# A change to a kernel

A Trainium2 kernel in raw Bass. Each change is traced through the code before it is run; then its result is given, and at the end why.

## The inputs

The reference program's inputs, by name, type and shape:

~~~text
x: float32 [4, 512, 512]
ctx_1024: float32 [4, 512, 256]
L0_xattn_Wq: float32 [128, 256]
L0_xattn_bq: float32 [128]
L0_xattn_Wk: float32 [128, 256]
L0_xattn_bk: float32 [128]
L0_ffn_w1: float32 [2048, 512]
L0_ffn_b1: float32 [2048]
L0_ffn_w2: float32 [512, 2048]
L0_ffn_b2: float32 [512]
~~~

## The kernel

This version passes the check below.

~~~python
from contextlib import ExitStack
import concourse.bass as bass
from concourse import mybir
from concourse.alu_op_type import AluOpType as ALU
ACT = mybir.ActivationFunctionType
AX = mybir.AxisListType
F32 = mybir.dt.float32
F16 = mybir.dt.float16
BF16 = mybir.dt.bfloat16
U8 = mybir.dt.uint8
I32 = mybir.dt.int32
U32 = mybir.dt.uint32
LN_SCALE = 2.0 ** 10
PROB_SCALE = 2.0 ** 15
HIDDEN_TOP = 2.0 ** 14
LN_EPS = 1e-5
QUANT_EPS = 1e-8
WARM_UP = 10
ROUND = 1.5 * 2.0 ** 23
def xattn_ffn(nc, x, ctx_in, Wq, bq, Wk, bk, w1, b1, w2, b2, out):
    B, L, D = x.shape
    C = ctx_in.shape[2]
    H = Wq.shape[0]
    F = w1.shape[0]
    P = 128
    NT = L // P
    NC = C // P
    ND = D // P
    NF = F // P
    Q = 4
    R = P // Q
    NCH = 8
    WN = F * D // P
    CH = WN // NCH
    assert ctx_in.shape[1] == L and D == L and H == P and D == ND * P
    with ExitStack() as stack:
        def sb(name, shape, dt=F32):
            return stack.enter_context(nc.sbuf_tensor(name, shape, dt))
        def sem(name):
            return stack.enter_context(nc.semaphore(name))
        x_sb = sb("x_sb", [P, B, NT, D])
        w1_raw = sb("w1_raw", [P, F // R, P])
        w2_raw = sb("w2_raw", [P, D // R, F // Q])
        w1T = sb("w1T", [P, NF, ND // 2, P, 2], F16)
        x2T = sb("x2T", [P, 2, B, ND, L], F16)
        scratch = sb("scratch", [P, 2, NT, D])
        probs = scratch[:, 0]
        xn = scratch[:, 1]
        x2n = sb("x2n", [P, NT, ND // 2, P, 2])
        W_raw = x2n[:, 0:2].rearrange("p a b c s -> p a (b c s)")[:, :, 0:C]
        W_columns = W_raw.rearrange("p s (i k) -> p s k i", k=NC)
        ctx_sb = sb("ctx_sb", [P, L // R, C // Q])
        ctxT = sb("ctxT", [P, NC, L])
        qkT = sb("qkT", [P, 2, L])
        WT = sb("WT", [P, 2, NC, H])
        xnT = sb("xnT", [P, 2, ND, L], F16)
        probsT = sb("probsT", [P, 2, NT, L], F16)
        tern = sb("tern", [P, 2, CH], F16)
        abs_out = sb("abs_out", [P, CH], U8)
        x_out = sb("x_out", [P, D], U8)
        b2_sb = sb("b2_sb", [P, D])
        ident = sb("ident", [P, P])
        b1_rows = sb("b1_rows", [NF, P])
        b1_col = sb("b1_col", [P, NF])
        bqk = sb("bqk", [P, 2])
        h_scale = sb("h_scale", [P, NF])
        h_unscale = sb("h_unscale", [P, NF])
        bound = sb("bound", [P, NF])
        abs_sum = sb("abs_sum", [P, 2, NCH])
        abs_row = sb("abs_row", [P, 2])
        abs_all = sb("abs_all", [P, 2])
        scale = sb("scale", [P, 2])
        inv_scale = sb("inv_scale", [P, 2])
        stats = sb("stats", [P, NT, 6])
        mv = sb("mv", [P, NT, 2])
        var_eps = sb("var_eps", [P, NT])
        neg_mean = sb("neg_mean", [P, NT])
        xsum = sb("xsum", [P, NT])
        xsquare = sb("xsquare", [P, NT])
        rstd = sb("rstd", [P, NT])
        stats2 = sb("stats2", [P, NT, 6])
        mv2 = sb("mv2", [P, NT, 2])
        var_eps2 = sb("var_eps2", [P, NT])
        neg_mean2 = sb("neg_mean2", [P, NT])
        rstd2 = sb("rstd2", [P, NT])
        minus_half = sb("minus_half", [P, NT])
        row_max = sb("row_max", [P, NT])
        row_sum = sb("row_sum", [P, NT])
        row_inv = sb("row_inv", [P, NT])
        w1_flat = w1_raw[:].rearrange("p a b -> p (a b)")
        w2T = w1_flat[:, 0:WN // 2].bitcast(BF16).rearrange("p (k e) -> p k e", k=NF)
        gT_hi = w1_flat[:, WN // 2:WN].bitcast(F16).rearrange("p (k t) -> p k t", k=NF)
        gT_lo = scratch[:].rearrange("p a b c -> p (a b c)").bitcast(F16).rearrange("p (k t) -> p k t", k=NF)
        ps_t = [stack.enter_context(nc.psum_tensor(f"ps_t{i}", [P, L], F32)) for i in range(4)]
        ps_e = [stack.enter_context(nc.psum_tensor(f"ps_e{i}", [P, L], F32)) for i in range(4)]
        W_here, b1_here, bqk_here = sem("W_here"), sem("b1_here"), sem("bqk_here")
        ctx_here = sem("ctx_here")
        x_here = sem("x_here")
        w_here = [[sem(f"w{m + 1}_here{h}") for h in range(2)] for m in range(2)]
        b2_here, out_done = sem("b2_here"), sem("out_done")
        ident_zero, ident_done = sem("ident_zero"), sem("ident_done")
        neg_mean_done = sem("neg_mean_done")
        ln_step, rstd_done, xn_done = sem("ln_step"), sem("rstd_done"), sem("xn_done")
        ln2_step, rstd2_done, x2n_done = sem("ln2_step"), sem("rstd2_done"), sem("x2n_done")
        scaled, rounded = sem("scaled"), sem("rounded")
        probs_done = sem("probs_done")
        b2_added = sem("b2_added")
        abs_all_done = sem("abs_all_done")
        WT_ready, b1T_ready = sem("WT_ready"), sem("b1T_ready")
        ctxT_ready, qk_ready, scores_ready = sem("ctxT_ready"), sem("qk_ready"), sem("scores_ready")
        xnT_ready, probsT_ready, attn_ready = sem("xnT_ready"), sem("probsT_ready"), sem("attn_ready")
        x2T_ready, hidden_ready, y_ready = sem("x2T_ready"), sem("hidden_ready"), sem("y_ready")
        WT_done, qkT_done = sem("WT_done"), sem("qkT_done")
        exp_done, abs_done = sem("exp_done"), sem("abs_done")
        xsum_done, xsquare_done = sem("xsum_done"), sem("xsquare_done")
        probsT_hi_done, xnT_hi_done, x2T_hi_done = sem("probsT_hi_done"), sem("xnT_hi_done"), sem("x2T_hi_done")
        gelu_done, gT_hi_done = sem("gelu_done"), sem("gT_hi_done")
        stats_done, mv_done = sem("stats_done"), sem("mv_done")
        stats2_done, mv2_done = sem("stats2_done"), sem("mv2_done")
        max_done, inv_done, x2_done, y_done = sem("max_done"), sem("inv_done"), sem("x2_done"), sem("y_done")
        abs_row_done, scale_done, inv_scale_done = sem("abs_row_done"), sem("scale_done"), sem("inv_scale_done")
        tern_done, turned_done = sem("tern_done"), sem("turned_done")
        bound_step, h_scale_done, w2T_done = sem("bound_step"), sem("h_scale_done"), sem("w2T_done")
        b1_col_done = sem("b1_col_done")
        minus_half_done, zeros_done = sem("minus_half_done"), sem("zeros_done")
        bank_read = [sem(f"bank_read{j}") for j in range(4)]
        LAST = B - 1
        def n_xn(b):
            return 3 * b - 1 if b else 0
        def n_probs(b):
            return n_xn(b) + 1
        def n_x2(b):
            return n_probs(b + 1) + 1 if b < LAST else AFTER_A + GROUPS
        AFTER_A = n_probs(LAST) + 2
        GROUPS = NF // 4
        def n_hidden(b, g):
            first = isinstance(b, int) and b == 0
            return AFTER_A + g if first else AFTER_A + GROUPS * b + 1 + g
        BY_DVE = 2
        BY_ACT = 3
        W1_PLAN = [[[], [], [], [], []], [[], [], [], [], []], [[], [0, 1], [2], [], []], [[], [3, 4], [5], [6], [7]]]
        def chunk_views(m, c):
            if m == 0:
                src = w1_raw[:].rearrange("p (q k) e -> p q k e", q=Q)[:, :, 2 * c:2 * c + 2]
                dst = w1T[:, 2 * c:2 * c + 2].rearrange("p k h f s -> p (k h f s)").bitcast(U32).rearrange(
                    "p (k h q r) -> p q (k h) r", k=2, h=ND // 2, q=Q)
            else:
                src = w2_raw[:].rearrange("p e (k c) -> p e k c", c=R)[:, :, 2 * c:2 * c + 2]
                dst = w2T[:, 2 * c:2 * c + 2].rearrange("p k (e r) -> p e k r", r=R)
            return src, dst
        def whole_view(m, c):
            src, _ = chunk_views(m, c)
            return src.bitcast(F16 if m == 0 else BF16)[:, :, :, 0:src.shape[-1]]
        def chunk_shape(m, flat):
            if m == 0:
                return flat.rearrange("p (q k e) -> p q k e", q=Q, k=2)
            return flat.rearrange("p (e k c) -> p e k c", k=2, c=R)
        X2_AFTER = [1] * LAST + [NT - 2]
        x_tiles = x.rearrange("b (t p) d -> b p t d", p=P)
        ctx_view = ctx_in.rearrange("b (tb r) (q c) -> b q r tb c", r=R, q=Q)
        out_tiles = out.rearrange("b (t p) d -> b p t d", p=P)
        w_views = [w1.rearrange("(fb r) (q d) -> q r fb d", r=R, q=Q), w2.rearrange("(eb r) (q f) -> q r eb f", r=R, q=Q)]
        b1_view = b1.rearrange("(q k c) -> k q c", q=Q, k=NF)
        raws = [w1_raw, w2_raw]
        block = stack.enter_context(nc.Block())
        @block.sync
        def _(sp):
            def load_ctx(b):
                if b:
                    sp.wait_ge(ctxT_ready, b)
                for q in range(Q):
                    sp.dma_start(ctx_sb[q * R:(q + 1) * R], ctx_view[b, q]).then_inc(ctx_here, 16)
            def load_x(b):
                if b:
                    sp.wait_ge(x_here, 16 * b)
                sp.dma_start(x_sb[:, b], x_tiles[b]).then_inc(x_here, 16)
            def load_w(m, h):
                n = raws[m].shape[1] // 2
                for q in range(Q):
                    sp.dma_start(raws[m][q * R:(q + 1) * R, h * n:(h + 1) * n, :],
                                 w_views[m][q, :, h * n:(h + 1) * n, :]).then_inc(w_here[m][h], 16)
            load_ctx(0)
            load_x(0)
            sp.dma_start(bqk[:, 0:1], bq.rearrange("(p a) -> p a", a=1)).then_inc(bqk_here, 16)
            sp.dma_start(bqk[:, 1:2], bk.rearrange("(p a) -> p a", a=1)).then_inc(bqk_here, 16)
            load_ctx(1)
            load_x(1)
            load_w(0, 0)
            load_ctx(2)
            load_w(0, 1)
            load_x(2)
            load_ctx(3)
            load_x(3)
            load_w(1, 0)
            sp.dma_start(b2_sb[:], b2.rearrange("(a d) -> a d", a=1).to_broadcast([P, D])).then_inc(b2_here, 16)
            load_w(1, 1)
            with sp.Fori(0, B) as b:
                for t in range(NT):
                    sp.wait_ge(y_done, NT * b + t + 1)
                    sp.dma_start(out_tiles[b, :, t], x_sb[:, b, t]).then_inc(out_done, 16)
            sp.wait_ge(out_done, 16 * B * NT)
        @block.gpsimd
        def _(pool):
            def inverse_std(b, mv_t, ready, ve, nm, step_done, r, r_done):
                pool.wait_ge(ready, NT * b + NT)
                nc.gpsimd.tensor_scalar(ve[:], mv_t[:, :, 1], LN_EPS, None, ALU.add).then_inc(step_done, 1)
                nc.gpsimd.tensor_scalar(nm[:], mv_t[:, :, 0], -1.0, None, ALU.mult).then_inc(step_done, 1)
                pool.wait_ge(step_done, 2 * b + 2)
                nc.gpsimd.tensor_tensor(r[:], ve[:], minus_half[:], ALU.pow).then_inc(r_done, 1)
                pool.wait_ge(r_done, b + 1)
            def mean_of_sums(b):
                pool.wait_ge(xsum_done, NT * (b - BY_ACT + 1))
                nc.gpsimd.tensor_scalar(neg_mean[:], xsum[:], -1.0 / D, 1.0, ALU.mult, ALU.mult).then_inc(neg_mean_done, 1)
            def inverse_std_of_sums(b):
                n = b - BY_ACT
                pool.wait_ge(xsquare_done, NT * (n + 1))
                nc.gpsimd.tensor_scalar(var_eps[:], xsquare[:], 1.0 / D, LN_EPS, ALU.mult, ALU.add).then_inc(ln_step, 1)
                pool.wait_ge(ln_step, 2 * BY_ACT + n + 1)
                nc.gpsimd.tensor_tensor(rstd[:], var_eps[:], minus_half[:], ALU.pow).then_inc(rstd_done, 1)
                pool.wait_ge(rstd_done, b + 1)
            def layernorm(b):
                if b < BY_ACT:
                    inverse_std(b, mv, mv_done, var_eps, neg_mean, ln_step, rstd, rstd_done)
                else:
                    inverse_std_of_sums(b)
                if b:
                    pool.wait_ge(xnT_ready, ND * b)
                for t in range(NT if b else BY_DVE):
                    nc.gpsimd.tensor_scalar(xn[:, t], x_sb[:, b, t], neg_mean[:, t:t + 1], rstd[:, t:t + 1],
                                            ALU.add, ALU.mult).then_inc(xn_done, 1)
            def layernorm2(b):
                inverse_std(b, mv2, mv2_done, var_eps2, neg_mean2, ln2_step, rstd2, rstd2_done)
                if b:
                    pool.wait_ge(x2T_ready, ND * b)
                else:
                    pool.wait_ge(WT_ready, 1)
                for t in range(NT):
                    nc.gpsimd.tensor_scalar(x2n[:, t].rearrange("p h (q c) s -> p q h (c s)", q=Q),
                                            x_sb[:, b, t].rearrange("p (q h c) -> p q h c", q=Q, h=ND // 2),
                                            neg_mean2[:, t:t + 1], rstd2[:, t:t + 1],
                                            ALU.add, ALU.mult).then_inc(x2n_done, 1)
            def normalise_probs(b):
                for t in range(NT):
                    pool.wait_ge(inv_done, NT * b + t + 1)
                    nc.gpsimd.tensor_scalar(probs[:, t], probs[:, t], row_inv[:, t:t + 1], PROB_SCALE,
                                            ALU.mult, ALU.mult).then_inc(probs_done, 1)
            def add_b2(b):
                if b == 0:
                    pool.wait_ge(b2_here, 16)
                for t in range(NT):
                    pool.wait_ge(x2n_done, NT * b + t + 1)
                    nc.gpsimd.tensor_tensor(x_sb[:, b, t], x_sb[:, b, t], b2_sb[:], ALU.add).then_inc(b2_added, 1)
            def weight_total(m):
                pool.wait_ge(abs_row_done, m + 1)
                nc.gpsimd.partition_all_reduce(abs_all[:, m:m + 1], abs_row[:, m:m + 1], P,
                                               bass.bass_isa.ReduceOp.add).then_inc(abs_all_done, 1)
            def round_weights(m, chunks):
                pool.wait_ge(inv_scale_done, m + 1)
                for c in chunks:
                    src, _ = chunk_views(m, c)
                    nc.gpsimd.tensor_scalar(src, src, inv_scale[:, m:m + 1], ROUND, ALU.mult,
                                            ALU.add).then_inc(scaled, 1)
                    pool.wait_ge(scaled, NCH * m + c + 1)
                    nc.gpsimd.tensor_scalar(whole_view(m, c), src, -ROUND, 1.0, ALU.add,
                                            ALU.mult).then_inc(rounded, 1)
            def unscale(c):
                pool.wait_ge(turned_done, NCH + c + 1)
                for k in (2 * c, 2 * c + 1):
                    nc.gpsimd.tensor_scalar(w2T[:, k], w2T[:, k], h_unscale[:, k:k + 1], 1.0,
                                            ALU.mult, ALU.mult).then_inc(w2T_done, 1)
            nc.gpsimd.memset(ident[:], 0.0).then_inc(ident_zero, 1)
            pool.wait_ge(ident_zero, 1)
            nc.gpsimd.affine_select(out=ident[:], in_=ident[:], compare_op=ALU.not_equal, fill=1.0, base=0,
                                    pattern=[[-1, P]], channel_multiplier=1).then_inc(ident_done, 1)
            pool.wait_ge(minus_half_done, 1)
            layernorm(0)
            normalise_probs(0)
            for b in range(B):
                if BY_ACT <= b + 1 < B:
                    mean_of_sums(b + 1)
                if b < LAST:
                    normalise_probs(b + 1)
                if b == 1:
                    weight_total(0)
                if b < LAST:
                    layernorm(b + 1)
                if b == 1:
                    round_weights(0, (0, 1, 2, 3))
                elif b == 2:
                    round_weights(0, (4, 5, 6, 7))
                elif b == LAST:
                    weight_total(1)
                    round_weights(1, range(NCH))
                layernorm2(b)
            for c in range(NCH):
                unscale(c)
            for b in range(B):
                add_b2(b)
        @block.tensor
        def _(pe):
            def project(b, e_free):
                pe.wait_ge(ctxT_ready, b + 1)
                for s in range(2):
                    e_free(s)
                    for k in range(NC):
                        mm = nc.tensor.matmul(ps_e[s][:], WT[:, s, k], ctxT[:, k], start=(k == 0), stop=(k == NC - 1))
                    mm.then_inc(qk_ready, 1)
            def scores(b, e_free):
                pe.wait_ge(qkT_done, 2 * b + 2)
                for t in range(NT):
                    if t >= 2:
                        e_free(t)
                    nc.tensor.matmul(ps_e[t][:], qkT[:, 0, t * P:(t + 1) * P], qkT[:, 1], start=True,
                                     stop=True).then_inc(scores_ready, 1)
            def turn_probs(b):
                pe.wait_ge(probs_done, NT * b + NT)
                for j in range(NT):
                    pe.wait_ge(bank_read[j], n_probs(b))
                    for t in range(NT):
                        mm = nc.tensor.transpose(ps_t[j][:, t * P:(t + 1) * P], probs[:, t, j * P:(j + 1) * P], ident[:])
                    mm.then_inc(probsT_ready, 1)
            def turn_xn(b):
                pe.wait_ge(xn_done, NT * b + NT)
                for j in range(ND):
                    if b:
                        pe.wait_ge(bank_read[j], n_xn(b))
                    for t in range(NT):
                        mm = nc.tensor.transpose(ps_t[j][:, t * P:(t + 1) * P], xn[:, t, j * P:(j + 1) * P], ident[:])
                    mm.then_inc(xnT_ready, 1)
            def turn_x2n(b):
                pe.wait_ge(x2n_done, NT * b + NT)
                for j in range(ND):
                    pe.wait_ge(bank_read[j], n_x2(b))
                    for t in range(NT):
                        mm = nc.tensor.transpose(ps_t[j][:, t * P:(t + 1) * P], x2n[:, t, j // 2, :, j % 2], ident[:])
                    mm.then_inc(x2T_ready, 1)
            def attend(b, free, tiles=range(NT)):
                for t in tiles:
                    free(t)
                    for n, (u, v) in enumerate(((0, 0), (0, 1), (1, 0))):
                        for j in range(NT):
                            if t == 0 and n == 0:
                                if j == 0:
                                    pe.wait_ge(xnT_hi_done, ND * b + ND)
                                pe.wait_ge(probsT_hi_done, NT * b + j + 1)
                            if t == 0 and n == 1:
                                pe.wait_ge(bank_read[j], n_probs(b) + 1)
                            if t == 0 and n == 2:
                                pe.wait_ge(bank_read[j], n_xn(b) + 1)
                            mm = nc.tensor.matmul(ps_e[t][:], xnT[:, u, j, t * P:(t + 1) * P], probsT[:, v, j],
                                                  start=(n == 0 and j == 0), stop=(n == 2 and j == NT - 1))
                    mm.then_inc(attn_ready, 1)
            def step(b):
                def e_free(t):
                    if b:
                        pe.wait_ge(x2_done, NT * b - NT + t + 1)
                    else:
                        pe.wait_ge(exp_done, t + 1)
                turn_xn(b)
                if b < LAST:
                    project(b + 1, e_free)
                turn_probs(b)
                if b < LAST:
                    scores(b + 1, e_free)
                    def e_free(t):
                        pe.wait_ge(exp_done, NT * b + NT + t + 1)
                attend(b, e_free, range(X2_AFTER[b] + 1))
                if b > 0:
                    turn_x2n(b - 1)
                attend(b, e_free, range(X2_AFTER[b] + 1, NT))
            def hidden(b, g, first_weights=False):
                for t in range(4):
                    if first_weights and t % 2 == 0:
                        pe.wait_ge(turned_done, 2 * g + t // 2 + 1)
                    pe.wait_ge(bank_read[t], n_hidden(b, g))
                    for v in range(2):
                        for j in range(ND):
                            mm = nc.tensor.matmul(ps_t[t][:], w1T[:, g * 4 + t, j // 2, :, j % 2], x2T[:, v, b, j],
                                                  start=(v == 0 and j == 0), stop=(v == 1 and j == ND - 1))
                    mm.then_inc(hidden_ready, 1)
            def output(b, free, first_weights=False):
                for t in range(NT):
                    free(t)
                    for k in range(NF):
                        if t == 0 and first_weights:
                            pe.wait_ge(w2T_done, k + 1)
                        if t == 0:
                            pe.wait_ge(bank_read[k % 4], n_hidden(b, k // 4) + 1)
                        for part in (gT_hi, gT_lo):
                            mm = nc.tensor.matmul(ps_e[t][:], part[:, k, t * P:(t + 1) * P], w2T[:, k],
                                                  start=(k == 0 and part is gT_hi), stop=(k == NF - 1 and part is gT_lo))
                    mm.then_inc(y_ready, 1)
            pe.wait_ge(zeros_done, 1)
            for _ in range(WARM_UP):
                nc.tensor.matmul(ps_e[0][:], tern[:, 0, 0:P], tern[:, 0, 0:L], start=True, stop=True)
            pe.wait_ge(ident_done, 1)
            pe.wait_ge(W_here, 16 * 2)
            for s in range(2):
                for k in range(NC):
                    mm = nc.tensor.transpose(ps_e[2][:, (2 * s + k) * P:(2 * s + k + 1) * P],
                                             W_columns[:, s, k], ident[:])
            mm.then_inc(WT_ready, 1)
            pe.wait_ge(b1_here, 16)
            nc.tensor.transpose(ps_e[3][:, 0:NF], b1_rows[:], ident[0:NF, 0:NF]).then_inc(b1T_ready, 1)
            pe.wait_ge(WT_done, 1)
            project(0, lambda s: None)
            scores(0, lambda t: pe.wait_ge(b1_col_done, 1))
            for b in range(B):
                step(b)
            with pe.Fori(0, GROUPS) as g:
                hidden(0, g, first_weights=True)
            output(0, lambda t: pe.wait_ge(x2_done, NT * LAST + t + 1), first_weights=True)
            turn_x2n(LAST)
            with pe.Fori(1, B) as b:
                with pe.Fori(0, GROUPS) as g:
                    hidden(b, g)
                output(b, lambda t: pe.wait_ge(y_done, NT * b - NT + t + 1))
        @block.scalar
        def _(act):
            def copy_qk(b):
                for s in range(2):
                    act.wait_ge(qk_ready, 2 * b + s + 1)
                    nc.scalar.activation(qkT[:, s], ps_e[s][:], ACT.Identity,
                                         bias=bqk[:, s:s + 1]).then_inc(qkT_done, 1)
            def exps(b):
                for t in range(NT):
                    act.wait_ge(max_done, NT * b + t + 1)
                    nc.scalar.activation(probs[:, t], ps_e[t][:], ACT.Exp, bias=row_max[:, t:t + 1],
                                         accum_out=row_sum[:, t:t + 1]).then_inc(exp_done, 1)
            def high_probs(b):
                for j in range(NT):
                    act.wait_ge(probsT_ready, NT * b + j + 1)
                    nc.scalar.copy(probsT[:, 0, j], ps_t[j][:]).then_inc(probsT_hi_done, 1)
            def high_ln(ready, b, dst, done):
                for j in range(ND):
                    act.wait_ge(ready, ND * b + j + 1)
                    nc.scalar.mul(dst(j), ps_t[j][:], LN_SCALE).then_inc(done, 1)
            def sum_x(b):
                act.wait_ge(x_here, 16 * b + 16)
                if b > BY_ACT:
                    act.wait_ge(xsquare_done, NT * (b - BY_ACT))
                for t in range(NT):
                    if t:
                        act.wait_ge(xsum_done, NT * (b - BY_ACT) + t)
                    nc.scalar.activation(x_out[:], x_sb[:, b, t], ACT.Identity,
                                         accum_out=xsum[:, t:t + 1]).then_inc(xsum_done, 1)
            def sum_squares(b):
                act.wait_ge(neg_mean_done, b - BY_ACT + 1)
                for t in range(NT):
                    if t:
                        act.wait_ge(xsquare_done, NT * (b - BY_ACT) + t)
                    nc.scalar.activation(x_out[:], x_sb[:, b, t], ACT.Square, bias=neg_mean[:, t:t + 1],
                                         accum_out=xsquare[:, t:t + 1]).then_inc(xsquare_done, 1)
            def sum_abs(m, chunks=range(NCH)):
                flat = raws[m][:].rearrange("p a b -> p (a b)")
                for c in chunks:
                    if c % (NCH // 2) == 0:
                        act.wait_ge(w_here[m][c // (NCH // 2)], 16 * Q)
                    if m or c:
                        act.wait_ge(abs_done, NCH * m + c)
                    nc.scalar.activation(abs_out[:], flat[:, c * CH:(c + 1) * CH], ACT.Abs,
                                         accum_out=abs_sum[:, m, c:c + 1]).then_inc(abs_done, 1)
            def step(b):
                high_ln(xnT_ready, b, lambda j: xnT[:, 0, j], xnT_hi_done)
                if b == 1:
                    sum_abs(0, (4, 5, 6))
                if BY_ACT <= b + 1 < B:
                    sum_x(b + 1)
                if b < LAST:
                    copy_qk(b + 1)
                high_probs(b)
                if b == 1:
                    sum_abs(0, [7])
                if b < LAST:
                    exps(b + 1)
                if BY_ACT <= b + 1 < B:
                    sum_squares(b + 1)
                if b == LAST:
                    sum_abs(1, range(4, NCH))
                if b > 0:
                    high_ln(x2T_ready, b - 1, lambda j: x2T[:, 0, b - 1, j], x2T_hi_done)
                if b == 0:
                    sum_abs(0, range(4))
                elif b == 2:
                    sum_abs(1, range(4))
            def gelus(b, g):
                for pair in range(2):
                    for t in (2 * pair, 2 * pair + 1):
                        act.wait_ge(hidden_ready, NF * b + 4 * g + t + 1)
                        nc.scalar.activation(ps_t[t][:], ps_t[t][:], ACT.Gelu, scale=1.0 / LN_SCALE,
                                             bias=b1_col[:, bass.ds(4 * g + t, 1)]).then_inc(gelu_done, 1)
                    for t in (2 * pair, 2 * pair + 1):
                        act.wait_ge(gelu_done, NF * b + 4 * g + t + 1)
                        nc.scalar.activation(gT_hi[:, 4 * g + t], ps_t[t][:], ACT.Identity,
                                             scale=h_scale[:, bass.ds(4 * g + t, 1)]).then_inc(gT_hi_done, 1)
            act.dma_start(W_raw[:, 0, :], Wq).then_inc(W_here, 16)
            act.dma_start(W_raw[:, 1, :], Wk).then_inc(W_here, 16)
            act.dma_start(b1_rows[:].rearrange("k (q c) -> k q c", q=Q), b1_view).then_inc(b1_here, 16)
            act.wait_ge(WT_ready, 1)
            nc.scalar.copy(WT[:].rearrange("p s k h -> p (s k h)"), ps_e[2][:]).then_inc(WT_done, 1)
            act.wait_ge(bqk_here, 16 * 2)
            copy_qk(0)
            exps(0)
            for b in range(B):
                step(b)
            act.wait_ge(turned_done, NCH)
            act.wait_ge(h_scale_done, 1)
            gelus(0, 0)
            with act.Fori(1, GROUPS) as g:
                gelus(0, g)
            high_ln(x2T_ready, LAST, lambda j: x2T[:, 0, LAST, j], x2T_hi_done)
            with act.Fori(1, B) as b:
                with act.Fori(0, GROUPS) as g:
                    gelus(b, g)
        @block.vector
        def _(dve):
            def turn_ctx(b):
                dve.wait_ge(ctx_here, 16 * Q * (b + 1))
                if b:
                    dve.wait_ge(qk_ready, 2 * b)
                nc.vector.transpose(ctxT[:].rearrange("p k (tb r) -> p tb k r", r=R),
                                    ctx_sb[:].rearrange("p tb (c k) -> p tb k c", c=R)).then_inc(ctxT_ready, 1)
            def low_probs(b, tiles=range(NT)):
                for j in tiles:
                    dve.wait_ge(probsT_hi_done, NT * b + j + 1)
                    nc.vector.tensor_tensor(probsT[:, 1, j], ps_t[j][:], probsT[:, 0, j],
                                            ALU.subtract).then_inc(bank_read[j], 1)
            def low_ln(hi_done, b, hi, lo):
                for j in range(ND):
                    dve.wait_ge(hi_done, ND * b + j + 1)
                    nc.vector.scalar_tensor_tensor(out=lo(j), in0=ps_t[j][:], scalar=LN_SCALE, in1=hi(j),
                                                   op0=ALU.mult, op1=ALU.subtract).then_inc(bank_read[j], 1)
            def low_x2(b):
                low_ln(x2T_hi_done, b, lambda j: x2T[:, 0, b, j], lambda j: x2T[:, 1, b, j])
            def inverse(b, t):
                dve.wait_ge(exp_done, NT * b + t + 1)
                nc.vector.reciprocal(row_inv[:, t:t + 1], row_sum[:, t:t + 1]).then_inc(inv_done, 1)
            def maxima(b, tiles=range(NT)):
                for t in tiles:
                    dve.wait_ge(scores_ready, NT * b + t + 1)
                    nc.vector.tensor_reduce(row_max[:, t:t + 1], ps_e[t][:], AX.X, ALU.max,
                                            negate=True).then_inc(max_done, 1)
                    if t >= 2:
                        inverse(b, t - 2)
            def moments(b):
                dve.wait_ge(x_here, 16 * b + 16)
                for t in range(NT):
                    nc.vector.bn_stats(stats[:, t], x_sb[:, b, t]).then_inc(stats_done, 1)
                for t in range(NT):
                    dve.wait_ge(stats_done, NT * b + t + 1)
                    nc.vector.bn_aggr(mv[:, t], stats[:, t]).then_inc(mv_done, 1)
            def moments2(b, t):
                dve.wait_ge(x2_done, NT * b + t + 1)
                nc.vector.bn_stats(stats2[:, t], x_sb[:, b, t]).then_inc(stats2_done, 1)
            def residual(b, t):
                dve.wait_ge(attn_ready, NT * b + t + 1)
                nc.vector.scalar_tensor_tensor(out=x_sb[:, b, t], in0=ps_e[t][:], scalar=1.0 / (LN_SCALE * PROB_SCALE),
                                               in1=x_sb[:, b, t], op0=ALU.mult, op1=ALU.add).then_inc(x2_done, 1)
            def aggregate2(b):
                for t in range(NT):
                    dve.wait_ge(stats2_done, NT * b + t + 1)
                    nc.vector.bn_aggr(mv2[:, t], stats2[:, t]).then_inc(mv2_done, 1)
            def abs_rows(m):
                dve.wait_ge(abs_done, NCH * (m + 1))
                nc.vector.tensor_reduce(abs_row[:, m:m + 1], abs_sum[:, m], AX.X, ALU.add).then_inc(abs_row_done, 1)
            def quantiser_scale(m):
                dve.wait_ge(abs_all_done, m + 1)
                nc.vector.tensor_scalar(scale[:, m:m + 1], abs_all[:, m:m + 1], 1.0 / (F * D), QUANT_EPS,
                                        ALU.mult, ALU.max).then_inc(scale_done, 1)
                dve.wait_ge(scale_done, m + 1)
                nc.vector.reciprocal(inv_scale[:, m:m + 1], scale[:, m:m + 1]).then_inc(inv_scale_done, 1)
            def quantise(m, c):
                n = NCH * m + c
                _, dst = chunk_views(m, c)
                t_out = tern[:, n % 2] if m == 0 else tern[:, n % 2].bitcast(BF16)
                dve.wait_ge(rounded, n + 1)
                if n >= 2:
                    dve.wait_ge(turned_done, n - 1)
                nc.vector.tensor_scalar(chunk_shape(m, t_out), whole_view(m, c), -1.0, 1.0, ALU.max,
                                        ALU.min).then_inc(tern_done, 1)
                dve.wait_ge(tern_done, n + 1)
                if m == 0:
                    flat = t_out.bitcast(U32).rearrange("p (q n r) -> p q n r", q=Q, r=R)
                else:
                    flat = t_out.rearrange("p (e k c) -> p e k c", k=2, c=R)
                nc.vector.transpose(dst, flat).then_inc(turned_done, 1)
            def end_of_moments2(b):
                moments2(b, NT - 2)
                moments2(b, NT - 1)
                aggregate2(b)
            def step(b):
                low_ln(xnT_hi_done, b, lambda j: xnT[:, 0, j], lambda j: xnT[:, 1, j])
                if 0 < b < LAST:
                    end_of_moments2(b - 1)
                for c in W1_PLAN[b][0]:
                    quantise(0, c)
                low_probs(b, range(NT - 1))
                if b < LAST:
                    maxima(b + 1, [0])
                low_probs(b, [NT - 1])
                if b == LAST:
                    end_of_moments2(b - 1)
                if b < LAST:
                    maxima(b + 1, [1])
                    maxima(b + 1, range(2, NT))
                    inverse(b + 1, NT - 2)
                    inverse(b + 1, NT - 1)
                    if b == 1:
                        abs_rows(0)
                    if b + 1 < BY_ACT:
                        moments(b + 1)
                    if b == 1:
                        turn_ctx(3)
                for t in range(NT):
                    for c in W1_PLAN[b][1 + t]:
                        quantise(0, c)
                    residual(b, t)
                    if b == 1 and t == 0:
                        scale_gelu()
                        quantiser_scale(0)
                    if b == LAST and t == 0:
                        abs_rows(1)
                    if b == LAST and t == 1:
                        quantiser_scale(1)
                    if b and t == X2_AFTER[b]:
                        low_x2(b - 1)
                    if 0 < t < NT - 1:
                        moments2(b, t - 1)
                if b == 0:
                    turn_ctx(2)
            def scale_gelu():
                dve.wait_ge(b1_col_done, 1)
                nc.vector.tensor_scalar(bound[:].bitcast(I32), b1_col[:].bitcast(I32), 0x7FFFFFFF, None,
                                        ALU.bitwise_and).then_inc(bound_step, 1)
                dve.wait_ge(bound_step, 1)
                nc.vector.tensor_scalar(bound[:], bound[:], float(D + 1), None, ALU.add).then_inc(bound_step, 1)
                dve.wait_ge(bound_step, 2)
                nc.vector.tensor_scalar(bound[:].bitcast(I32), bound[:].bitcast(I32), 0x7F800000, None,
                                        ALU.bitwise_and).then_inc(bound_step, 1)
                dve.wait_ge(bound_step, 3)
                nc.vector.tensor_scalar(h_unscale[:], bound[:], 1.0 / HIDDEN_TOP, None, ALU.mult).then_inc(bound_step, 1)
                dve.wait_ge(bound_step, 4)
                nc.vector.reciprocal(h_scale[:], h_unscale[:]).then_inc(h_scale_done, 1)
            def low_gelus(b, g, tiles=range(4)):
                for t in tiles:
                    dve.wait_ge(gT_hi_done, NF * b + 4 * g + t + 1)
                    nc.vector.scalar_tensor_tensor(out=gT_lo[:, 4 * g + t], in0=ps_t[t][:],
                                                   scalar=h_scale[:, bass.ds(4 * g + t, 1)], in1=gT_hi[:, 4 * g + t],
                                                   op0=ALU.mult, op1=ALU.subtract).then_inc(bank_read[t], 1)
            def results(b):
                for t in range(NT):
                    dve.wait_ge(y_ready, NT * b + t + 1)
                    dve.wait_ge(b2_added, NT * b + t + 1)
                    nc.vector.tensor_tensor(x_sb[:, b, t], ps_e[t][:], x_sb[:, b, t], ALU.add).then_inc(y_done, 1)
            nc.vector.memset(tern[:, 0, 0:L], 0.0).then_inc(zeros_done, 1)
            nc.vector.memset(minus_half[:], -0.5).then_inc(minus_half_done, 1)
            turn_ctx(0)
            dve.wait_ge(b1T_ready, 1)
            nc.vector.tensor_copy(b1_col[:], ps_e[3][:, 0:NF]).then_inc(b1_col_done, 1)
            moments(0)
            turn_ctx(1)
            dve.wait_ge(rstd_done, 1)
            for t in range(BY_DVE, NT):
                nc.vector.tensor_scalar(xn[:, t], x_sb[:, 0, t], neg_mean[:, t:t + 1], rstd[:, t:t + 1],
                                        ALU.add, ALU.mult).then_inc(xn_done, 1)
            maxima(0)
            inverse(0, NT - 2)
            inverse(0, NT - 1)
            for b in range(B):
                step(b)
            quantise(1, 0)
            for c in range(1, NCH + 1):
                low_gelus(0, (c - 1) // 2, (0, 1) if c % 2 else (2, 3))
                if c < NCH:
                    quantise(1, c)
                if c == 2:
                    end_of_moments2(LAST)
            results(0)
            low_x2(LAST)
            with dve.Fori(1, B) as b:
                with dve.Fori(0, GROUPS) as g:
                    low_gelus(b, g)
                results(b)
_INS = ["x", "ctx_1024", "L0_xattn_Wq", "L0_xattn_bq", "L0_xattn_Wk", "L0_xattn_bk",
        "L0_ffn_w1", "L0_ffn_b1", "L0_ffn_w2", "L0_ffn_b2"]
def kernel(**inputs):
    import numpy as np
    import concourse.bacc as bacc
    from concourse.bass_utils import run_bass_kernel_spmd
    nc = bacc.Bacc("TRN2", target_bir_lowering=False, num_devices=1)
    arrays, args = {}, []
    for name in _INS:
        a = np.ascontiguousarray(inputs[name])
        arrays[f"in_{name}"] = a
        args.append(nc.dram_tensor(f"in_{name}", a.shape, mybir.dt.from_np(a.dtype), kind="ExternalInput").ap())
    shape = arrays["in_x"].shape
    out = nc.dram_tensor("out", shape, F32, kind="ExternalOutput").ap()
    xattn_ffn(nc, *args, out)
    r = run_bass_kernel_spmd(nc, [arrays], core_ids=[0])
    return r.results[0]["out"]
~~~

## The check

Each version is built for the chip and then run in the instruction-level simulator with its race detector on. The run must end, and the outputs must be finite and agree with the reference within bounds. A version can fail by a data race, a semaphore race, a deadlock, NaN or inf, wrong values, a read of memory that it has not written, or a refusal by the build. The simulator fills memory that was never written with NaN and refuses most reads of bytes that still belong to an earlier tile. The race detector takes semaphore waits and drains, with what follows from them, as order. Queue order serves between TensorE's matmuls and transposes, except in the row-tile case below; on another engine it does not order a compute instruction's write after an earlier compute instruction's read, whatever the distance. It also counts as data races, when nothing orders them, two engines on one PSUM bank and 32-partition quadrant, reads included; two matmuls from different row tiles of one tiling mode into one bank and quadrant; and two Pool instructions in which different Q7 cores both read or both write the same 16 partitions, the cores being counted from each operand's start partition. A wait on an engine's compute instruction covers its earlier compute instructions. Most reads of SBUF or PSUM bytes last written under another tensor's name are refused, padding included.

## Change 1, to the kernel above

~~~diff
--- before.py
+++ after.py
@@ -155,6 +155,8 @@
             if m == 0:
                 return flat.rearrange("p (q k e) -> p q k e", q=Q, k=2)
             return flat.rearrange("p (e k c) -> p e k c", k=2, c=R)
+        HALVES = (slice(0, D // 2), slice(D // 2, D))
+        LAST_BANKS = (ps_e[NT - 1], ps_e[0])
         X2_AFTER = [1] * LAST + [NT - 2]
         x_tiles = x.rearrange("b (t p) d -> b p t d", p=P)
         ctx_view = ctx_in.rearrange("b (tb r) (q c) -> b q r tb c", r=R, q=Q)
@@ -194,11 +196,17 @@
             load_w(1, 0)
             sp.dma_start(b2_sb[:], b2.rearrange("(a d) -> a d", a=1).to_broadcast([P, D])).then_inc(b2_here, 16)
             load_w(1, 1)
-            with sp.Fori(0, B) as b:
-                for t in range(NT):
+            def store(b, tiles):
+                for t in tiles:
                     sp.wait_ge(y_done, NT * b + t + 1)
                     sp.dma_start(out_tiles[b, :, t], x_sb[:, b, t]).then_inc(out_done, 16)
-            sp.wait_ge(out_done, 16 * B * NT)
+            with sp.Fori(0, LAST) as b:
+                store(b, range(NT))
+            store(LAST, range(NT - 1))
+            for n, columns in enumerate(HALVES):
+                sp.wait_ge(y_done, NT * B + n)
+                sp.dma_start(out_tiles[LAST, :, NT - 1, columns], x_sb[:, LAST, NT - 1, columns]).then_inc(out_done, 16)
+            sp.wait_ge(out_done, 16 * (B * NT + 1))
         @block.gpsimd
         def _(pool):
             def inverse_std(b, mv_t, ready, ve, nm, step_done, r, r_done):
@@ -378,8 +386,8 @@
                             mm = nc.tensor.matmul(ps_t[t][:], w1T[:, g * 4 + t, j // 2, :, j % 2], x2T[:, v, b, j],
                                                   start=(v == 0 and j == 0), stop=(v == 1 and j == ND - 1))
                     mm.then_inc(hidden_ready, 1)
-            def output(b, free, first_weights=False):
-                for t in range(NT):
+            def output(b, free, first_weights=False, tiles=range(NT)):
+                for t in tiles:
                     free(t)
                     for k in range(NF):
                         if t == 0 and first_weights:
@@ -389,6 +397,15 @@
                         for part in (gT_hi, gT_lo):
                             mm = nc.tensor.matmul(ps_e[t][:], part[:, k, t * P:(t + 1) * P], w2T[:, k],
                                                   start=(k == 0 and part is gT_hi), stop=(k == NF - 1 and part is gT_lo))
+                    mm.then_inc(y_ready, 1)
+            def last_output():
+                for half, columns in enumerate(HALVES):
+                    pe.wait_ge(y_done, NT * LAST + half)
+                    for k in range(NF):
+                        for part in (gT_hi, gT_lo):
+                            mm = nc.tensor.matmul(LAST_BANKS[half][:, columns], part[:, k, (NT - 1) * P:NT * P],
+                                                  w2T[:, k, columns], start=(k == 0 and part is gT_hi),
+                                                  stop=(k == NF - 1 and part is gT_lo))
                     mm.then_inc(y_ready, 1)
             pe.wait_ge(zeros_done, 1)
             for _ in range(WARM_UP):
@@ -411,10 +428,14 @@
                 hidden(0, g, first_weights=True)
             output(0, lambda t: pe.wait_ge(x2_done, NT * LAST + t + 1), first_weights=True)
             turn_x2n(LAST)
-            with pe.Fori(1, B) as b:
+            with pe.Fori(1, LAST) as b:
                 with pe.Fori(0, GROUPS) as g:
                     hidden(b, g)
                 output(b, lambda t: pe.wait_ge(y_done, NT * b - NT + t + 1))
+            with pe.Fori(0, GROUPS) as g:
+                hidden(LAST, g)
+            output(LAST, lambda t: pe.wait_ge(y_done, NT * LAST - NT + t + 1), tiles=range(NT - 1))
+            last_output()
         @block.scalar
         def _(act):
             def copy_qk(b):
@@ -614,6 +635,8 @@
                 for t in range(NT):
                     for c in W1_PLAN[b][1 + t]:
                         quantise(0, c)
+                    if b == 0 and t == NT - 1:
+                        turn_ctx(2)
                     residual(b, t)
                     if b == 1 and t == 0:
                         scale_gelu()
@@ -626,8 +649,6 @@
                         low_x2(b - 1)
                     if 0 < t < NT - 1:
                         moments2(b, t - 1)
-                if b == 0:
-                    turn_ctx(2)
             def scale_gelu():
                 dve.wait_ge(b1_col_done, 1)
                 nc.vector.tensor_scalar(bound[:].bitcast(I32), b1_col[:].bitcast(I32), 0x7FFFFFFF, None,
@@ -647,8 +668,8 @@
                     nc.vector.scalar_tensor_tensor(out=gT_lo[:, 4 * g + t], in0=ps_t[t][:],
                                                    scalar=h_scale[:, bass.ds(4 * g + t, 1)], in1=gT_hi[:, 4 * g + t],
                                                    op0=ALU.mult, op1=ALU.subtract).then_inc(bank_read[t], 1)
-            def results(b):
-                for t in range(NT):
+            def results(b, tiles=range(NT)):
+                for t in tiles:
                     dve.wait_ge(y_ready, NT * b + t + 1)
                     dve.wait_ge(b2_added, NT * b + t + 1)
                     nc.vector.tensor_tensor(x_sb[:, b, t], ps_e[t][:], x_sb[:, b, t], ALU.add).then_inc(y_done, 1)
@@ -677,10 +698,18 @@
                     end_of_moments2(LAST)
             results(0)
             low_x2(LAST)
-            with dve.Fori(1, B) as b:
+            with dve.Fori(1, LAST) as b:
                 with dve.Fori(0, GROUPS) as g:
                     low_gelus(b, g)
                 results(b)
+            with dve.Fori(0, GROUPS) as g:
+                low_gelus(LAST, g)
+            results(LAST, range(NT - 1))
+            for n, columns in enumerate(HALVES):
+                dve.wait_ge(y_ready, NT * B + n)
+                dve.wait_ge(b2_added, NT * B)
+                nc.vector.tensor_tensor(x_sb[:, LAST, NT - 1, columns], LAST_BANKS[n][:, columns],
+                                        x_sb[:, LAST, NT - 1, columns], ALU.add).then_inc(y_done, 1)
 _INS = ["x", "ctx_1024", "L0_xattn_Wq", "L0_xattn_bq", "L0_xattn_Wk", "L0_xattn_bk",
         "L0_ffn_w1", "L0_ffn_b1", "L0_ffn_w2", "L0_ffn_b2"]
 def kernel(**inputs):
~~~

### Trace

1. Hunks in order, with B=4, NT=ND=4, NF=16, D=L=512, GROUPS=4 and LAST=3.
 - Constants `HALVES` (columns 0:256 and 256:512) and `LAST_BANKS` (`ps_e[3]`, `ps_e[0]`).
 - SP: the store loop covers b=0..2, then three tiles of b=3, then the last tile in two DMAs. The final `out_done` target becomes 16*17.
 - PE: `output` gets `tiles`, and new `last_output` writes the two half banks. The loop runs over b=1..2 and batch 3 is unrolled.
 - DVE step: `turn_ctx(2)` moves from after the residual loop of step 0 to before `residual(0, 3)`. It touches `ctxT`, `ctx_sb` and `ctxT_ready`.
 - DVE tail: `results` gets `tiles`, the loop runs over b=1..2, and batch 3 ends with two half additions into `x_sb`.

2. Names and shapes. `ps_e` is made before `HALVES` and `LAST_BANKS`, and `LAST` before them too. The output `LAST_BANKS[half][:, columns]` is [128,256] fp32, 1 KiB inside one 2 KiB bank. The moving operand `w2T[:, k, columns]` is [128,256] bf16 with unit step, and the stationary operand is [128,128] fp16, as in `output`. The half addition has one PSUM input and one SBUF input, all [128,256] at partition 0, so it stays within one PSUM tensor input for VectorE. The operands are legal.

3. Count of `y_ready`. `output(0)` gives 4, b=1 and b=2 reach 12, and `output(LAST, tiles=range(3))` reaches 15. `last_output` increments once per half, by indentation after its k loop, giving 16 and 17. DVE waits `NT * B + n`, that is 16 and 17. `results(LAST, range(3))` waits 13, 14, 15. All agree.

4. Count of `y_done`. Batches 0..2 give 12, three tiles give 15, and the halves give 16 and 17. SP waits 13, 14, 15 in `store(LAST, range(NT - 1))`, then `NT * B + n` = 16, 17. The number of DMAs is 12+3+2 = 17, so `out_done` ends at 272 and the wait is 16*(16+1) = 272. Only DVE raises `y_done`, in its own order, and `out_done` is waited on only at its full total, so no partial count can be mistaken.

5. Could half 0 overwrite `ps_e[3]` while batch 2 is still being read from it? The last reader is `results(2)` at t=3, whose increment is number 12. `pe.wait_ge(y_done, NT * LAST + half)` is 12 for half 0, which covers that read.

6. Could half 1 overwrite `ps_e[0]` too early? Its last reader is `results(LAST, ...)` at t=0, increment 13, and the wait for half 1 is 13. Meanwhile DVE may read `ps_e[1]`, `ps_e[2]` or `ps_e[3]`, which are other banks. That is why half 1 leaves `ps_e[3]`: DVE reads half 0 there while PE writes elsewhere. Since the collision unit is bank by quadrant, using disjoint columns of `ps_e[3]` would not have sufficed; separate banks do.

7. Accumulation flags. Each half has its own group: `start` at k=0 with `gT_hi`, `stop` at k=15 with `gT_lo`. The Trainium skill's PSUM page says a first matmul clears the written bits of its whole bank. Half 0's result in `ps_e[3]` is not in the bank cleared by half 1, and tile 0's result in `ps_e[0]` has already been read. Columns 256:512 of `ps_e[0]` are overwritten by the first matmul, then accumulated.

8. Are `gT_hi` and `gT_lo` of batch 3 complete for `last_output`? `output(LAST, ...)` starts at t=0, so it waits `bank_read[k % 4]` up to `n_hidden(3, k // 4) + 1` for all k. Those increments come from `low_gelus`, which itself waits for `gT_hi_done`. The waits precede `last_output` on PE. `w2T` was finished under `w2T_done` in batch 0.

9. Unrolled batch 3: `n_hidden(3, g)` takes the general branch (b is an int but not 0), giving AFTER_A + 12 + 1 + g, the same as the loop gave at b=3. `low_gelus(LAST, g)` waits 48 + 4g + t + 1, while ACT still runs `Fori(1, B)` and supplies 49..64. `output(LAST)` frees its tiles on `y_done` 9, 10, 11. Its integer-plus-register form already exists in `hidden(0, g)`.

10. `x_sb` halves. Is b2 already in the last tile? `dve.wait_ge(b2_added, NT * B)` is 16, the last of Pool's 16 additions. That Pool chain follows `x2n_done`, which follows `mv2_done` and so DVE's earlier `bn_stats` read of the tile, ordering the write after that read. The DMA of half 0 reads columns 0:256 after `y_done` 16, and DVE's second addition writes only 256:512. The two DMA destinations are disjoint.

11. `turn_ctx(2)` moved earlier. It waits `ctx_here` 192 and `qk_ready` 4. `load_ctx(2)` needs only `ctxT_ready` 2, raised by `turn_ctx(1)` long before. `qk_ready` 4 comes from `project(1)`, which precedes `scores(1)` on PE, and `maxima(1)` earlier in the same DVE step already waited on those scores. No cycle exists.

12. Does anything lose data by the move? `qk_ready` 4 shows that `project(1)`, the last reader of the old `ctxT`, is finished. The next reader, `project(2)`, waits `ctxT_ready` 3. SP refills `ctx_sb` for batch 3 only at `ctxT_ready` 3, after the transpose read it.

13. Did a user of `ctxT_ready` 3 rely on it covering `residual(0, 3)`, which now comes later? `project(2)` writes `ps_e[0]` and `ps_e[1]` with `e_free` on `x2_done` 1 and 2. `scores(2)` at t=2 and t=3 waits `x2_done` 3 and 4 itself. Pool's `layernorm2(0)` goes through `mv2_done`, and `moments2` waits for `x2_done`. SP's later loads write `ctx_sb`, `x_sb[:, 3]`, weights and `b2_sb`, not batch 0. Nothing leaned on the old order.

14. Forecast: no fault was found. The riskiest new access is the half 1 matmul into `ps_e[0]`, closed by `pe.wait_ge(y_done, NT * LAST + half)` at 13; the moved transpose is closed by `dve.wait_ge(qk_ready, 2 * b)`. The version is expected to pass.

Verdict before the run: it passes the check (chance of passing: 93 in 100).

### Result

The version passed the check.

## Why change 1 passed

A near version failed with a data race:

~~~text
PsumBankConflict: PSUM bank conflict (core 0): DVE READ(ps_e3) and the earlier PE WRITE(ps_e3) both use PSUM bank 7, partitions 0-31, and nothing orders them: the earlier instruction is PE instruction #1476 and engine DVE is only synchronized with PE instructions through #1455.
Prior Instruction I-2005 :  PE Matmult out=[dt.float32@ps_e3_set+256:[[512, 128], [1, 256]]] in=[dt.bfloat16@w1_raw_set+5376:[[16384, 128], [1, 256]], dt.float16@w1_raw_set+13696:[[16384, 128], [1, 128]]] start_tensor_calc=False stop_tensor_calc=False tile_size=(128, 128) tile_position=(0, 0) 
[cut]
~~~

From that version to this one:

~~~diff
--- before.py
+++ after.py
@@ -157,4 +157,5 @@
             return flat.rearrange("p (e k c) -> p e k c", k=2, c=R)
         HALVES = (slice(0, D // 2), slice(D // 2, D))
+        LAST_BANKS = (ps_e[NT - 1], ps_e[0])
         X2_AFTER = [1] * LAST + [NT - 2]
         x_tiles = x.rearrange("b (t p) d -> b p t d", p=P)
@@ -399,9 +400,9 @@
                     mm.then_inc(y_ready, 1)
             def last_output():
-                pe.wait_ge(y_done, NT * LAST)
-                for columns in HALVES:
+                for half, columns in enumerate(HALVES):
+                    pe.wait_ge(y_done, NT * LAST + half)
                     for k in range(NF):
                         for part in (gT_hi, gT_lo):
-                            mm = nc.tensor.matmul(ps_e[NT - 1][:, columns], part[:, k, (NT - 1) * P:NT * P],
+                            mm = nc.tensor.matmul(LAST_BANKS[half][:, columns], part[:, k, (NT - 1) * P:NT * P],
                                                   w2T[:, k, columns], start=(k == 0 and part is gT_hi),
                                                   stop=(k == NF - 1 and part is gT_lo))
@@ -708,5 +709,5 @@
                 dve.wait_ge(y_ready, NT * B + n)
                 dve.wait_ge(b2_added, NT * B)
-                nc.vector.tensor_tensor(x_sb[:, LAST, NT - 1, columns], ps_e[NT - 1][:, columns],
+                nc.vector.tensor_tensor(x_sb[:, LAST, NT - 1, columns], LAST_BANKS[n][:, columns],
                                         x_sb[:, LAST, NT - 1, columns], ALU.add).then_inc(y_done, 1)
 _INS = ["x", "ctx_1024", "L0_xattn_Wq", "L0_xattn_bq", "L0_xattn_Wk", "L0_xattn_bk",
~~~

It could most easily have broken in the overlap of the last tile's two halves: DVE adds half 0 while PE already computes half 1. Three lines keep it right. `LAST_BANKS = (ps_e[NT - 1], ps_e[0])` gives each half its own bank, and DVE reads the same `LAST_BANKS[n]`. `pe.wait_ge(y_done, NT * LAST + half)` is 12 for half 0, after batch 2's last read of `ps_e[3]`. It is 13 for half 1, after DVE has read tile 0 of batch 3 from `ps_e[0]`.

The near version put both halves in `ps_e[NT - 1]` behind one wait. Its message shows a PE write to `ps_e3` at `+256`, the columns of half 1, against a DVE read of `ps_e3`, likely half 0's addition. The offsets give k=10 (5376 = 10*512+256) with `gT_hi` (13696 = 8192+10*512+384), the 21st matmul of half 1. That fits #1476 against a DVE synchronised through #1455, likely half 0's last matmul.

The rule is in the message and on the Trainium skill's PSUM page: two engines may not use one bank and quadrant at once, and disjoint columns do not help. On silicon the page reports `PSUM_COLLISION` and wrong data; neither version was run on a chip.

The trace in hindsight. Step 6 decided it: separate banks for the two halves, with "disjoint columns of `ps_e[3]` would not have sufficed", which is what the near version's run shows. Steps 5 and 6 supply the waits 12 and 13 that free the two banks. Recounted: `y_ready` ends at 17, `y_done` at 17, and `out_done` at 16*17 = 272. The pass settles, for the simulator, the order of the moved `turn_ctx(2)` in steps 11 to 13 and the half-tile stores in step 10.

To carry over. When one PSUM tile's work is split so that one engine reads the first part while TensorE writes the second, check that the parts lie in different banks or quadrants, since disjoint columns of one bank and quadrant still collide, and that a wait covers the last reader of each bank reused.
